# Layer 0 pipeline: longer lag between scores and turned scores, whole projections per step, row maxima signalled per head pair, and constant rows written in two portions at start-up

A Trainium2 kernel in raw Bass, reviewed for correctness before it was run.

## The reference

~~~python
import numpy as np
import jax
import jax.numpy as jnp
def _softmax(x, axis=-1):
    return jax.nn.softmax(x, axis=axis)
def _gelu(x):
    return jax.nn.gelu(x, approximate=True)
def _silu(x):
    return jax.nn.silu(x)
def _sigmoid(x):
    return jax.nn.sigmoid(x)
def _layernorm(x, axis=-1, eps=1e-05):
    m = jnp.mean(x, axis=axis, keepdims=True)
    v = jnp.var(x, axis=axis, keepdims=True)
    return (x - m) / jnp.sqrt(v + eps)
def _scatter_add(tgt, idx, src, axis=0):
    return tgt.at[idx].add(src)
def _segment_sum(src, seg, n):
    return jax.ops.segment_sum(src, seg, n)
kernel_name = 'mk_xattn_seq_d2_seqx_r4_780fea'
def setup_inputs(seed: int=0):
    np.random.seed(seed)
    _w = jnp.asarray
    def _rec_inputs():
        import jax
        import jax.numpy as jnp
        _rk = jax.random.key(seed)
        x = -0.0002928 + 1 * jax.random.normal(jax.random.fold_in(_rk, 1), (8, 256, 512), jnp.float32)
        _lenS = 256 - jax.random.randint(jax.random.fold_in(_rk, 7), (8,), 0, max(1, 256 // 4) + 1, jnp.int32)
        _lenS2 = 256 - jax.random.randint(jax.random.fold_in(_rk, 8), (8,), 0, max(1, 256 // 4) + 1, jnp.int32)
        _ctx_2048P = jax.random.normal(jax.random.fold_in(_rk, 12), (8, 16, 512), jnp.float32)
        _ctx_2048c = jax.random.dirichlet(jax.random.fold_in(_rk, 512), 0.3 * jnp.ones((16,), jnp.float32), (8, 256))
        _ctx_2048t = jnp.einsum('bsk,bkd->bsd', _ctx_2048c, _ctx_2048P)
        _ctx_2048t = _ctx_2048t * jax.lax.rsqrt(jnp.mean(jnp.square(_ctx_2048t)) + 1e-12) * 0.953939
        ctx_2048 = -1.39393e-06 + 0.999914 * (_ctx_2048t + 0.3 * jax.random.normal(jax.random.fold_in(_rk, 612), (8, 256, 512), jnp.float32))
        _validS = jnp.arange(256)[None, :] < _lenS[:, None]
        _validS2 = jnp.arange(256)[None, :] < _lenS2[:, None]
        _causal = jnp.tril(jnp.ones((256, 256), dtype=bool))
        mask_Bx1x2048_bf1 = jnp.ones((8, 1, 512), dtype=bool)
        mask_1x1xSxS2_fc1 = jnp.where(jnp.broadcast_to(_validS2[0:1, None, None, :], (1, 1, 256, 256)), 1.0, 0.0).astype(jnp.float32)
        mask_Bx1xSxS2_ff1 = jnp.where(jnp.ones((8, 1, 256, 256), dtype=bool), 1.0, 0.0).astype(jnp.float32)
        return (x, ctx_2048, mask_Bx1x2048_bf1, mask_1x1xSxS2_fc1, mask_Bx1xSxS2_ff1)
    x, ctx_2048, mask_Bx1x2048_bf1, mask_1x1xSxS2_fc1, mask_Bx1xSxS2_ff1 = _rec_inputs()
    def _L0_xattn_setup():
        import jax, jax.numpy as jnp
        import numpy as np
        import math
        N_HEADS = 16
        EPS = 1e-05
        def _masked_instance_norm(x, mask):
            m = mask.astype(x.dtype)
            x = x * m
            n_valid = jnp.sum(m, axis=-1, keepdims=True)
            mean = jnp.sum(x, axis=-1, keepdims=True) / n_valid
            var = jnp.sum(x * x, axis=-1, keepdims=True) / n_valid - mean * mean
            x = (x - mean) / jnp.sqrt(jax.nn.relu(var) + EPS)
            return x * m
        key = jax.random.key(seed)
        ks = jax.random.split(key, 8)
        bs, c, t1, t2 = (2, 256, 512, 512)
        s = 1.0 / math.sqrt(c)
        return {'x': jax.random.normal(ks[0], (bs, c, t1), jnp.float32), 'mask': jnp.ones((bs, 1, t1), jnp.bool_), 'kv': jax.random.normal(ks[1], (bs, c, t2), jnp.float32), 'kv_mask': jnp.ones((bs, 1, t2), jnp.bool_), 'Wq': jax.random.normal(ks[2], (c, c), jnp.float32) * s, 'bq': jnp.zeros((c,), jnp.float32), 'Wk': jax.random.normal(ks[3], (c, c), jnp.float32) * s, 'bk': jnp.zeros((c,), jnp.float32), 'Wv': jax.random.normal(ks[4], (c, c), jnp.float32) * s, 'bv': jnp.zeros((c,), jnp.float32)}
    _L0_xattn_all = _L0_xattn_setup()
    _L0_xattn_in = {k: v for k, v in _L0_xattn_all.items() if k in ('Wq', 'bq', 'Wk', 'bk', 'Wv', 'bv')}
    del _L0_xattn_all
    def _L1_xattn_setup():
        import jax, jax.numpy as jnp
        import numpy as np
        H = 512
        NH = 16
        HD = H // NH
        EPS = 1e-05
        def gelu(x):
            return 0.5 * x * (1.0 + jnp.tanh(0.7978845608028654 * x * (1.0 + 0.044715 * x * x)))
        def layernorm(x, scale, bias):
            m = jnp.mean(x, axis=-1, keepdims=True)
            v = jnp.mean(jnp.square(x - m), axis=-1, keepdims=True)
            return (x - m) * jax.lax.rsqrt(v + EPS) * scale + bias
        def split_heads(x):
            b, s, _ = x.shape
            return x.reshape(b, s, NH, HD).transpose(0, 2, 1, 3)
        def merge_heads(x):
            b, nh, s, hd = x.shape
            return x.transpose(0, 2, 1, 3).reshape(b, s, nh * hd)
        def attention(q, k, v, mask):
            scores = jnp.einsum('bhqd,bhkd->bhqk', q, k) / jnp.sqrt(jnp.float32(HD))
            scores = scores * mask - 10000.0 * (1.0 - mask)
            probs = jax.nn.softmax(scores, axis=-1)
            return jnp.einsum('bhqk,bhkd->bhqd', probs, v)
        key = jax.random.key(seed)
        ks = jax.random.split(key, 16)
        b, s, t = (2, 256, 256)
        w = lambda k, i, o: jax.random.normal(k, (i, o), jnp.float32) * 0.02
        inp = {'hidden_states': jax.random.normal(ks[0], (b, s, H), jnp.float32), 'encoder_states': jax.random.normal(ks[1], (b, t, H), jnp.float32), 'ltor_mask': jnp.tril(jnp.ones((1, 1, s, s), jnp.float32)), 'cross_mask': jnp.ones((b, 1, s, t), jnp.float32), 'ln1_s': jnp.ones((H,), jnp.float32), 'ln1_b': jnp.zeros((H,), jnp.float32), 'w_qkv': w(ks[2], H, 3 * H), 'b_qkv': jnp.zeros((3 * H,), jnp.float32), 'w_ao': w(ks[3], H, H), 'b_ao': jnp.zeros((H,), jnp.float32), 'ln2_s': jnp.ones((H,), jnp.float32), 'ln2_b': jnp.zeros((H,), jnp.float32), 'w_q': w(ks[4], H, H), 'b_q': jnp.zeros((H,), jnp.float32), 'w_kv': w(ks[5], H, 2 * H), 'b_kv': jnp.zeros((2 * H,), jnp.float32), 'w_co': w(ks[6], H, H), 'b_co': jnp.zeros((H,), jnp.float32), 'ln3_s': jnp.ones((H,), jnp.float32), 'ln3_b': jnp.zeros((H,), jnp.float32), 'w1': w(ks[7], H, 4 * H), 'b1': jnp.zeros((4 * H,), jnp.float32), 'w2': w(ks[8], 4 * H, H), 'b2': jnp.zeros((H,), jnp.float32)}
        return inp
    _L1_xattn_all = _L1_xattn_setup()
    _L1_xattn_in = {k: v for k, v in _L1_xattn_all.items() if k in ('ln1_s', 'ln1_b', 'w_qkv', 'b_qkv', 'w_ao', 'b_ao', 'ln2_s', 'ln2_b', 'w_q', 'b_q', 'w_kv', 'b_kv', 'w_co', 'b_co', 'ln3_s', 'ln3_b', 'w1', 'b1', 'w2', 'b2')}
    del _L1_xattn_all
    return {'x': x, 'ctx_2048': ctx_2048, 'mask_Bx1x2048_bf1': mask_Bx1x2048_bf1, 'mask_1x1xSxS2_fc1': mask_1x1xSxS2_fc1, 'mask_Bx1xSxS2_ff1': mask_Bx1xSxS2_ff1, 'L0_xattn_Wq': _L0_xattn_in['Wq'], 'L0_xattn_bq': _L0_xattn_in['bq'], 'L0_xattn_Wk': _L0_xattn_in['Wk'], 'L0_xattn_bk': _L0_xattn_in['bk'], 'L0_xattn_Wv': _L0_xattn_in['Wv'], 'L0_xattn_bv': _L0_xattn_in['bv'], 'L1_xattn_ln1_s': _L1_xattn_in['ln1_s'], 'L1_xattn_ln1_b': _L1_xattn_in['ln1_b'], 'L1_xattn_w_qkv': _L1_xattn_in['w_qkv'], 'L1_xattn_b_qkv': _L1_xattn_in['b_qkv'], 'L1_xattn_w_ao': _L1_xattn_in['w_ao'], 'L1_xattn_b_ao': _L1_xattn_in['b_ao'], 'L1_xattn_ln2_s': _L1_xattn_in['ln2_s'], 'L1_xattn_ln2_b': _L1_xattn_in['ln2_b'], 'L1_xattn_w_q': _L1_xattn_in['w_q'], 'L1_xattn_b_q': _L1_xattn_in['b_q'], 'L1_xattn_w_kv': _L1_xattn_in['w_kv'], 'L1_xattn_b_kv': _L1_xattn_in['b_kv'], 'L1_xattn_w_co': _L1_xattn_in['w_co'], 'L1_xattn_b_co': _L1_xattn_in['b_co'], 'L1_xattn_ln3_s': _L1_xattn_in['ln3_s'], 'L1_xattn_ln3_b': _L1_xattn_in['ln3_b'], 'L1_xattn_w1': _L1_xattn_in['w1'], 'L1_xattn_b1': _L1_xattn_in['b1'], 'L1_xattn_w2': _L1_xattn_in['w2'], 'L1_xattn_b2': _L1_xattn_in['b2']}
def reference(x, ctx_2048, mask_Bx1x2048_bf1, mask_1x1xSxS2_fc1, mask_Bx1xSxS2_ff1, L0_xattn_Wq, L0_xattn_bq, L0_xattn_Wk, L0_xattn_bk, L0_xattn_Wv, L0_xattn_bv, L1_xattn_ln1_s, L1_xattn_ln1_b, L1_xattn_w_qkv, L1_xattn_b_qkv, L1_xattn_w_ao, L1_xattn_b_ao, L1_xattn_ln2_s, L1_xattn_ln2_b, L1_xattn_w_q, L1_xattn_b_q, L1_xattn_w_kv, L1_xattn_b_kv, L1_xattn_w_co, L1_xattn_b_co, L1_xattn_ln3_s, L1_xattn_ln3_b, L1_xattn_w1, L1_xattn_b1, L1_xattn_w2, L1_xattn_b2):
    import jax
    import jax.numpy as jnp
    def _L0_xattn_ref(x, mask, kv, kv_mask, Wq, bq, Wk, bk, Wv, bv):
        import jax, jax.numpy as jnp
        import numpy as np
        import math
        N_HEADS = 16
        EPS = 1e-05
        def _masked_instance_norm(x, mask):
            m = mask.astype(x.dtype)
            x = x * m
            n_valid = jnp.sum(m, axis=-1, keepdims=True)
            mean = jnp.sum(x, axis=-1, keepdims=True) / n_valid
            var = jnp.sum(x * x, axis=-1, keepdims=True) / n_valid - mean * mean
            x = (x - mean) / jnp.sqrt(jax.nn.relu(var) + EPS)
            return x * m
        bs, c, t1 = x.shape
        h = N_HEADS
        d = c // h
        scale = 1.0 / math.sqrt(d)
        q = jnp.einsum('oc,bct->bot', Wq, x) + bq[None, :, None]
        k = jnp.einsum('oc,bct->bot', Wk, kv) + bk[None, :, None]
        v = jnp.einsum('oc,bct->bot', Wv, kv) + bv[None, :, None]
        q = q.reshape(bs, h, d, t1).transpose(0, 1, 3, 2)
        k = k.reshape(bs, h, d, -1)
        v = v.reshape(bs, h, d, -1).transpose(0, 1, 3, 2)
        attn = jnp.einsum('bhqd,bhdk->bhqk', q * scale, k)
        attn = jnp.where(kv_mask[:, :, None, :], attn, -jnp.inf)
        attn = jax.nn.softmax(attn, axis=-1)
        mean = jnp.einsum('bhqk,bhkd->bhqd', attn, v)
        ex2 = jnp.einsum('bhqk,bhkd->bhqd', attn, v * v)
        std = jnp.sqrt(jax.nn.relu(ex2 - mean * mean))
        mean = mean.transpose(0, 1, 3, 2).reshape(bs, c, t1)
        std = std.transpose(0, 1, 3, 2).reshape(bs, c, t1)
        xn = _masked_instance_norm(x, mask)
        out = (xn * std + mean) * mask.astype(x.dtype)
        return out
    def _L1_xattn_ref(hidden_states, encoder_states, ltor_mask, cross_mask, ln1_s, ln1_b, w_qkv, b_qkv, w_ao, b_ao, ln2_s, ln2_b, w_q, b_q, w_kv, b_kv, w_co, b_co, ln3_s, ln3_b, w1, b1, w2, b2):
        import jax, jax.numpy as jnp
        import numpy as np
        H = 512
        NH = 16
        HD = H // NH
        EPS = 1e-05
        def gelu(x):
            return 0.5 * x * (1.0 + jnp.tanh(0.7978845608028654 * x * (1.0 + 0.044715 * x * x)))
        def layernorm(x, scale, bias):
            m = jnp.mean(x, axis=-1, keepdims=True)
            v = jnp.mean(jnp.square(x - m), axis=-1, keepdims=True)
            return (x - m) * jax.lax.rsqrt(v + EPS) * scale + bias
        def split_heads(x):
            b, s, _ = x.shape
            return x.reshape(b, s, NH, HD).transpose(0, 2, 1, 3)
        def merge_heads(x):
            b, nh, s, hd = x.shape
            return x.transpose(0, 2, 1, 3).reshape(b, s, nh * hd)
        def attention(q, k, v, mask):
            scores = jnp.einsum('bhqd,bhkd->bhqk', q, k) / jnp.sqrt(jnp.float32(HD))
            scores = scores * mask - 10000.0 * (1.0 - mask)
            probs = jax.nn.softmax(scores, axis=-1)
            return jnp.einsum('bhqk,bhkd->bhqd', probs, v)
        ln_out = layernorm(hidden_states, ln1_s, ln1_b)
        qkv = ln_out @ w_qkv + b_qkv
        q, k, v = jnp.split(qkv, 3, axis=-1)
        ctx = merge_heads(attention(split_heads(q), split_heads(k), split_heads(v), ltor_mask))
        attn_out = ctx @ w_ao + b_ao
        x = hidden_states + attn_out
        ln_out = layernorm(x, ln2_s, ln2_b)
        q = ln_out @ w_q + b_q
        kv = encoder_states @ w_kv + b_kv
        k, v = jnp.split(kv, 2, axis=-1)
        ctx = merge_heads(attention(split_heads(q), split_heads(k), split_heads(v), cross_mask))
        cross_out = ctx @ w_co + b_co
        x = x + cross_out
        ln_out = layernorm(x, ln3_s, ln3_b)
        mlp_out = gelu(ln_out @ w1 + b1) @ w2 + b2
        return x + mlp_out
    x = _L0_xattn_ref(x, mask_Bx1x2048_bf1, ctx_2048, mask_Bx1x2048_bf1, L0_xattn_Wq, L0_xattn_bq, L0_xattn_Wk, L0_xattn_bk, L0_xattn_Wv, L0_xattn_bv)
    x = _L1_xattn_ref(x, ctx_2048, mask_1x1xSxS2_fc1, mask_Bx1xSxS2_ff1, L1_xattn_ln1_s, L1_xattn_ln1_b, L1_xattn_w_qkv, L1_xattn_b_qkv, L1_xattn_w_ao, L1_xattn_b_ao, L1_xattn_ln2_s, L1_xattn_ln2_b, L1_xattn_w_q, L1_xattn_b_q, L1_xattn_w_kv, L1_xattn_b_kv, L1_xattn_w_co, L1_xattn_b_co, L1_xattn_ln3_s, L1_xattn_ln3_b, L1_xattn_w1, L1_xattn_b1, L1_xattn_w2, L1_xattn_b2)
    return x
_drawn_inputs = setup_inputs
def setup_inputs(seed=0):
    import zlib
    import numpy as np
    out = dict(_drawn_inputs(seed))
    spreads = {'L0_xattn_bq': (0.0, 0.1),
     'L0_xattn_bk': (0.0, 2.0),
     'L0_xattn_bv': (0.0, 0.1),
     'L1_xattn_ln1_s': (1.0, 0.6),
     'L1_xattn_ln1_b': (0.0, 0.422),
     'L1_xattn_b_qkv': (0.0, 0.1),
     'L1_xattn_b_ao': (0.0, 0.1),
     'L1_xattn_ln2_s': (1.0, 0.6),
     'L1_xattn_ln2_b': (0.0, 2.0),
     'L1_xattn_b_q': (0.0, 2.0),
     'L1_xattn_b_kv': (0.0, 0.1),
     'L1_xattn_b_co': (0.0, 0.1),
     'L1_xattn_ln3_s': (1.0, 0.2),
     'L1_xattn_ln3_b': (0.0, 0.374),
     'L1_xattn_b1': (0.0, 0.1),
     'L1_xattn_b2': (0.0, 0.1)}
    factors = {'L1_xattn_w_q': 64.0}
    for name, (base, spread) in spreads.items():
        noise = np.random.default_rng([zlib.crc32(name.encode()), seed]).standard_normal(out[name].shape)
        drawn = base * np.exp(spread * noise) if base else spread * noise
        out[name] = jnp.asarray(drawn.astype(out[name].dtype))
    for name, factor in factors.items():
        out[name] = (out[name] * factor).astype(out[name].dtype)
    return out
~~~

## The kernel before

This version passed the check below.

Parts that the change does not touch are left out, as marked.

~~~python
from contextlib import ExitStack
import numpy as np
import concourse.bass as bass
from concourse import mybir
F32 = mybir.dt.float32
F32R = mybir.dt.float32r
U8 = mybir.dt.uint8
I32 = mybir.dt.int32
ALU = mybir.AluOpType
ACT = mybir.ActivationFunctionType
AX = mybir.AxisListType.X
P = 128
NB = 8
S = 256
D = 512
NH = 16
SB = S // P
DC = D // P
HG = 4
NG = NH // HG
QD = P // HG
HD0 = S // NH
HD1 = D // NH
FF = 4 * D
FC = FF // P
EPS = 1e-5
FAR = 1.0e30
OFF = 10000.0
NEVER = 3.0e38
ROOT_GUESS = 0x5F3759DF
DMA = 16
ONE_AT, FAR_AT, FAR_OFF = range(3)
ROWS = 64
CONST = 32
# ... lines 35 to 47 left out
def inverse_root_step(eng, links, part, var, y, u):
# ... lines 49 to 51 left out
    if part == 0:
        linked(eng.tensor_scalar(y.bitcast(I32), var.bitcast(I32), 1, None, ALU.logical_shift_right))
        linked(eng.tensor_scalar(y.bitcast(I32), y.bitcast(I32), -1, ROOT_GUESS, ALU.mult, ALU.add))
    else:
        linked(eng.tensor_tensor(u, y, y, ALU.mult))
        linked(eng.scalar_tensor_tensor(out=u, in0=u, scalar=-0.5, in1=var, op0=ALU.mult, op1=ALU.mult))
        linked(eng.scalar_tensor_tensor(out=var if part == 3 else y, in0=u, scalar=1.5, in1=y, op0=ALU.add, op1=ALU.mult))
def layer0(nc, d, g):
    GROUPS = NB * NG
    PAIRS = GROUPS // 2
    LAG = 12
    RING, PROBS, OUTS = 4, 4, 3
    FINISH = 5
    X, ident, row, moments, ps = g["X"], g["ident"], g["row"], g["moments"], g["ps"]
    z, x_mean, x_var, six, two = g["z0"], g["x_mean"], g["x_var"], g["six"], g["two"]
    SC, ST, VB, MB = 0, 4, 6, 7
    LAST = NB - 1
    def turn_step(w):
        return 1 if w < GROUPS else 2
    def items_at(w, s):
        if s in (2, 3, 5, 6) and w % 2 == 0 and w // 2 + 1 < PAIRS:
            return [("q" if s < 4 else "k", w // 2 + 1, ((s + 1) % 3,))]
        if s == turn_step(w) and 0 <= w - 1 < GROUPS:
            return [("turn", w - 1, (0, 1))]
        if s == 6 and w % 4 == 3 and w + 1 < GROUPS:
            return [("v", (w + 1) // 2, (0, 1))]
        if s == 6 and w % 4 == 1 and w < GROUPS:
            return [("v", w // 4 * 2 + 1, (0, 1))]
        if s == 4 and w == 0:
            return [("v", 0, (0, 1))]
        return []
# ... lines 83 to 85 left out
    with ExitStack() as ctx:
        def sb(name, shape, dt=F32):
            return ctx.enter_context(nc.sbuf_tensor(name, shape, dt))
        def sem(name):
            return g["whole"].enter_context(nc.semaphore("l0_" + name))
        std_a = sb("std_a", [P, SB, D])
        mean_a = sb("mean_a", [P, SB, D])
        mean_in = [None, sb("mean_in1", [P, SB, D])]
        second = [None, sb("second1", [P, SB, D])]
        rz = sb("rz", [P, SB, D])
        mask = [None, sb("mask1", [P, D]), None]
        v_out = sb("v_out", [P, OUTS, D])
        mask[0] = sb("mask0", [P, D])
        with nc.sbuf_tensor("w_lo0", [P, SB, 3 * S], F32R) as w_lo0:
# ... lines 100 to 102 left out
        m_in = sb("m_in", [P, NB, D], U8)
        far = sb("far", [P, D])
        mask[2] = sb("mask2", [P, D])
        ring = sb("ring", [P, RING, 4, D], F32R)
# ... lines 107 to 109 left out
        shares_of = sb("shares_of", [P, 2, 2, D], F32R)
        scrap = sb("scrap", [P, D])
        b0 = sb("b0", [P, 2, SB])
        bv0 = sb("bv0", [P, S])
        ident_r = sb("ident_r", [P, P], F32R)
        nmax = sb("nmax", [P, 2, DC, HG])
        wide = sb("wide", [P, DC, P], F32R)
        top = sb("top", [P, 2, D], F32R)
        v = sb("v", [P, DC, NH, 4 * HD0])
        prob = sb("prob", [P, PROBS, 2, D])
        sums = sb("sums", [P, NB, 3, SB])
# ... lines 121 to 124 left out
        wq, wk, wv = (w0[:, :, S * k:S * (k + 1)] for k in range(3))
        wide_tops = wide[:, :, 0:2 * HG].rearrange("p j (h e) -> p j h e", e=2)
        s_set = sem("set")
        s_wk, s_wq, s_wv = sem("wk"), sem("wq"), sem("wv")
        s_ident = sem("ident")
        s_first_bits = sem("first_bits")
        s_first_c, s_first_x = sem("first_c"), sem("first_x")
# ... lines 132 to 137 left out
        s_load = [sem(f"load{k}") for k in range(2)]
        s_bits = sem("bits")
        s_zero = sem("zero")
        s_const = sem("const")
        s_one = sem("one")
        s_far_out = sem("far_out")
        s_first_out = {name: sem("first_out_" + name) for name in "qk"}
        s_first_in = [sem(f"first_in{p}") for p in range(2)]
        s_out = {name: sem("rows_" + name) for name in "qk"}
        s_top = sem("top")
        s_ring = {name: [sem(f"ring_{name}{k}") for k in range(RING)] for name in "qk"}
        s_score = sem("score")
        s_max = sem("max")
        s_hi = sem("hi")
        s_wide = sem("wide")
        s_st = sem("st")
        s_exp = sem("exp")
        s_pv = sem("pv")
        s_item = sem("item")
# ... lines 157 to 166 left out
        s_mask = sem("mask")
        s_far = sem("far")
        s_masked = sem("masked")
        s_stat = sem("stat")
# ... lines 171 to 201 left out
        def rows_of(i):
            return slice(ROWS * i, ROWS * (i + 1))
        g["gates"] = {
            "loads": [(s_big, 5 * DMA)],
            "q weights": [(s_wself[0], DMA)],
            "k weights": [(s_wself[1], DMA)],
            "v weights": [(s_wself[2], DMA)],
            "turn before last": [(s_free, freed("turn", GROUPS - 2))],
            "last turn": [(s_free, freed("turn", GROUPS - 1))],
            "maxima": [(s_max, 8 * GROUPS)],
            "turned but one": [(s_st, 8 * (GROUPS - 1))],
# ... lines 213 to 218 left out
    def sync(eng, lead):
# ... lines 220 to 222 left out
        def regroup(n):
# ... lines 224 to 227 left out
            for k in range(2):
                head = HG * G + 2 * p + k
                at = HD0 * (head % (NH // 2))
                base = 2 * QD * k
                eng.dma_start(d["sums0"][b % 2, head:head + 1, :], v_out[base + 2 * HD0:base + 2 * HD0 + 1, n % OUTS, :])\
                   .then_inc(s_re[n % OUTS], DMA)
                for j, dst in enumerate((mean_in, second)):
                    eng.dma_start(dst[b % 2][at:at + HD0, G // 2, :], v_out[base + HD0 * j:base + HD0 * (j + 1), n % OUTS, :])\
                       .then_inc(s_re[n % OUTS], DMA)
        def constants_out(k, src, done):
            for i in range(2):
                eng.dma_start(d["rows0"][k].rearrange("s p (i r) t -> i r (s p) t", i=2)[i, CONST:CONST + HD0],
                              src[ROWS * i + CONST:ROWS * i + CONST + HD0, None, :].broadcast_to([HD0, 2 * RING, D]))\
                   .then_inc(done, DMA)
        def far_out(b):
            eng.wait_ge(s_far, b + 1)
            if b:
                for n in range(max(NG * (b - 1), 1), NG * b):
                    eng.wait_ge(s_ring["k"][n % RING], loads_of(n) * DMA)
                if b == 1:
                    for p in range(2):
                        eng.wait_ge(s_first_in[p], 2 * DMA)
            constants_out(1, far, s_far_out)
        def rows_out(name, m, slots=(0, 1)):
            k, at = "qk".index(name), slice(2 * m % RING + slots[0], 2 * m % RING + slots[-1] + 1)
            eng.wait_ge(s_high[name], m + 1)
            taken(eng, name, m)
            for n in range(2 * m - RING, 2 * m - RING + 2):
                if n == 0:
                    for p in range(2):
                        eng.wait_ge(s_first_in[p], 2 * DMA)
                elif n > 0:
                    eng.wait_ge(s_ring[name][n % RING], loads_of(n) * DMA)
            src = shares_of[ROWS * slots[0]:ROWS * (slots[-1] + 1), k, :, :]
            for part, row in ((0, 0), (0, 48), (1, 16)) if name == "q" else ((0, 0), (0, 16), (1, 48)):
                eng.dma_start(d["rows0"][k, at].rearrange("s p (i r) t -> (s p i) r t", r=ROWS)[:, row:row + HD0, :],
                              src[:, part, :].bitcast(F32))\
                   .then_inc((s_first_out if m == 0 and slots == (0,) else s_out)[name], DMA)
        def constants_written(name, n):
            if name == "q":
                eng.wait_ge(s_const, 2 * DMA)
            else:
                eng.wait_ge(s_far_out, 2 * DMA * (n // NG + 1))
        def first_rows_in(name, p):
            k = "qk".index(name)
            eng.wait_ge(s_first_out[name], 3 * DMA)
            constants_written(name, 0)
            eng.dma_start(ring[:, 0, 2 * k + p, :].bitcast(F32), d["rows0"][k, 0, p]).then_inc(s_first_in[p], DMA)
        def rows_in(name, n):
            k = "qk".index(name)
            written(eng, name, n // 2)
            constants_written(name, n)
            if n >= RING:
                eng.wait_ge(s_st, 8 * (n - RING) + 8)
            eng.dma_start(ring[:, n % RING, 2 * k:2 * k + 2, :].bitcast(F32),
                          d["rows0"][k, n % RING].rearrange("p r t -> r p t"))\
               .then_inc(s_ring[name][n % RING], DMA)
        def tops_in(n):
            taken(eng, "turn", n)
            for h in range(HG):
                at = ROWS * (h % 2) + CONST + 1
                eng.dma_start(q_rows[at:at + 2, n % RING, h // 2, :].bitcast(F32),
                              top[2 * h:2 * h + 2, n % 2, :].bitcast(F32)).then_inc(s_top, DMA)
        bits = d["mask0"].rearrange("b o t -> o b t").broadcast_to([P, NB, D])
        eng.dma_start(c_in[:, 0, :, :], d["ctx"][0].rearrange("(h p) t -> p h t", p=P)).then_inc(s_first_c, DMA)
        eng.dma_start(w0[:, :, S:2 * S], d["w0"][:, :, S:2 * S]).then_inc(s_wk, DMA)
        eng.dma_start(X[:, 0, :, :], d["x"][0].rearrange("(h p) t -> p h t", p=P)).then_inc(s_first_x, DMA)
        eng.dma_start(w0[:, :, 0:S], d["w0"][:, :, 0:S]).then_inc(s_wq, DMA)
        eng.wait_ge(s_one, 1)
        constants_out(0, scrap, s_const)
        far_out(0)
        rows_out("k", 0, (0,))
        rows_out("q", 0, (0,))
        for p in range(2):
            first_rows_in("k", p)
            first_rows_in("q", p)
        eng.dma_start(ident[:], d["ident"]).then_inc(s_ident, DMA)
        eng.dma_start(w0[:, :, 2 * S:], d["w0"][:, :, 2 * S:]).then_inc(s_wv, DMA)
        eng.dma_start(bv0[:], d["bv0"]).then_inc(s_wv, DMA)
        rows_out("k", 0, (1,))
        rows_out("q", 0, (1,))
        rows_in("k", 1)
        rows_in("q", 1)
        eng.dma_start(m_in[:, 1:, :], bits[:, 1:, :]).then_inc(s_bits, DMA)
        load(1)
        for dst, src in ((g["gb"][:], d["gb"]), (g["b_feat"][:], d["b_feat"]), (g["b1"][:], d["b1"]),
                         (g["b_self"][:, 0:1, :], d["b_row"][:, 0:1, :]),
                         (g["mask_self"][:], d["mask_self"][0].rearrange("a (j p) k -> p (a j) k", p=P))):
            eng.dma_start(dst, src).then_inc(s_big, DMA)
        def shares_in(b):
            for k in range(OUTS):
                eng.wait_ge(s_re[k], regrouped(2 * NG * (b + 1) - 1, k))
            eng.dma_start(z[:], d["sums0"][b % 2].rearrange("h (a e) -> (h a) e", a=P // NH)).then_inc(s_z, DMA)
        def shares_out(b):
            eng.wait_ge(s_rz, b + 1)
            eng.dma_start(d["shares0"][b % 2].rearrange("h (a e) -> (h a) e", a=P // NH), z[:]).then_inc(s_rd, DMA)
            if b:
                eng.wait_ge(s_fin, FINISH * (b - 1) + 2)
            eng.wait_ge(s_rd, (b + 1) * DMA)
            for c in range(SB):
                eng.dma_start(rz[:, c, :], d["shares0"][b % 2, NH // 2 * c:NH // 2 * (c + 1), None, :]
                              .broadcast_to([NH // 2, HD0, D])).then_inc(s_rw, DMA)
        for w in range(GROUPS + 3):
            n, b, ahead = w - 2, w // NG - 1, w // 2 + 1
            if w % NG == 2 and b >= 0:
                shares_in(b)
            if 0 <= n < GROUPS:
                regroup(2 * n)
            if 0 <= w - 1 < GROUPS:
                tops_in(w - 1)
            lead(w, False)
            if w % NG == 2 and b >= 0:
                shares_out(b)
            if w % NG == 2 and b + 2 < NB:
                far_out(b + 2)
            if w % 2 and ahead < PAIRS:
                rows_out("k", ahead)
                rows_in("q", 2 * ahead)
                rows_in("k", 2 * ahead)
# ... lines 347 to 349 left out
            if 0 <= n < GROUPS:
                regroup(2 * n + 1)
            if w % 2 and ahead < PAIRS:
                rows_in("q", 2 * ahead + 1)
                rows_in("k", 2 * ahead + 1)
            if w % 2 == 0 and ahead < PAIRS:
                rows_out("q", ahead)
            if w == GROUPS - 2:
                made(eng, "k", PAIRS - 1)
                for k in range(3):
                    eng.dma_start(g["w_raw"][:, :, D * k:D * (k + 1)], d["w_self"][:, :, D * k:D * (k + 1)])\
                       .then_inc(s_wself[k], DMA)
            lead(w, True)
    def tensor(eng, lead):
        def item(name, n, parts=(0, 1)):
# ... lines 365 to 375 left out
            if name in "qk":
                col = slice(P * half, P * (half + 1))
                if b == 0:
                    if half == 0 and 0 in parts:
                        eng.wait_ge(s_first_x if name == "q" else s_first_c, DMA)
                    for c in parts:
                        src = X[:, 0, c, :] if name == "q" else c_in[:, 0, c, :]
                        mm = eng.matmul(bank, (wq if name == "q" else wk)[:, c, col], src,
                                        start=(c == 0), stop=(c == SB - 1))
                else:
                    k = "qk".index(name)
                    rests, src = ((s_xl, (x_hi, x_lo)), (s_cl, (c_hi, c_lo)))[k]
                    for c in parts:
                        if n == 2:
# ... lines 390 to 392 left out
                        for i, (a, z_) in enumerate(((0, 0), (0, 1), (1, 0))):
                            mm = eng.matmul(bank, w_terms[k][a][:, c, col], src[z_][:, c, :],
                                            start=(c == 0 and i == 0), stop=(c == SB - 1 and i == 2))
            elif name == "v":
# ... lines 397 to 424 left out
        def weighted(M):
# ... lines 426 to 432 left out
            for k in range(2):
                mm = eng.matmul(ps[2 * QD * k:2 * QD * (k + 1), VB, :], v[:, c, HG * G + 2 * p + k, :],
                                prob[:, M % PROBS, k, :], start=(c == 0), stop=(c == DC - 1))
            mm.then_inc(s_pv, 1)
# ... lines 437 to 444 left out
        for w in range(GROUPS + 2):
            for s in range(8):
                N = 8 * w + s
                M = N - LAG
                if w < GROUPS:
                    if w == 0 and s in (0, 4):
                        eng.wait_ge(s_first_in[s // 4], 2 * DMA)
                    if w and s == 0:
                        landed(eng, w)
                    if N >= 2:
                        eng.wait_ge(s_max, N - 1)
                    scores(N)
                if N < LAG:
                    busy((0, 0, 3, 2, 0, 8, 0, 7, 0, 0, 1, 1)[N], VB, k_rows[:, 0, 0, :])
                if 0 <= M < 8 * GROUPS:
                    if M % 8 == 0:
                        eng.wait_ge(s_top, HG * DMA * (M // 8 + 1))
                    if M:
                        eng.wait_ge(s_exp, M)
                    turned(M)
                if 0 <= M - 1 < 8 * GROUPS:
                    weighted(M - 1)
                lead(w, s, False)
                for x in items_at(w, s):
                    item(*x)
                lead(w, s, True)
    def vector(eng, lead):
# ... lines 472 to 506 left out
        def values(n):
# ... lines 508 to 511 left out
            half = slice(NH // 2 * hf, NH // 2 * (hf + 1))
            eng.tensor_tensor(v[:, :, half, 0:HD0],
                              ps[:, MB, :].rearrange("p (c h e) -> p c h e", c=DC, e=HD0),
                              bv0[:, P * hf:P * (hf + 1)].rearrange("p (h e) -> p h e", e=HD0)[:, None, :, :]
                              .broadcast_to([P, DC, NH // 2, HD0]), ALU.add).then_inc(s_free, 1)
        def masked_x(b, h):
            if h == 0:
                made(eng, "q", 2 * b + 1)
                eng.tensor_reduce(cnt[:, b, 0:1], mask[b % 3][:], AX, ALU.add)
            eng.tensor_tensor_reduce(X[:, b, h, :], X[:, b, h, :], mask[b % 3][:], 1.0, 0.0, ALU.mult, ALU.add,
                                     sums[:, b, 0, h:h + 1]).then_inc(links.sem, 1)
            eng.wait_ge(links.sem, links.after())
        def squares_of_x(b, h):
            if b == 0 and h == 0:
                eng.wait_ge(s_const, 2 * DMA)
            eng.tensor_tensor_reduce(scrap[:], X[:, b, h, :], X[:, b, h, :], 1.0, 0.0,
                                     ALU.mult, ALU.add, sums[:, b, 1, h:h + 1]).then_inc(links.sem, 1)
            eng.wait_ge(links.sem, links.after())
        def moments_of_x(b):
            eng.reciprocal(cnt[:, b, 1:2], cnt[:, b, 0:1]).then_inc(links.sem, 1)
            eng.wait_ge(links.sem, links.after())
            eng.tensor_scalar(x_mean[:, b, :], sums[:, b, 0, :], cnt[:, b, 1:2], None, ALU.mult).then_inc(links.sem, 1)
            eng.wait_ge(links.sem, links.after())
            eng.tensor_scalar(x_var[:, b, :], sums[:, b, 1, :], cnt[:, b, 1:2], None, ALU.mult).then_inc(links.sem, 1)
            eng.wait_ge(links.sem, links.after())
            eng.tensor_tensor(sums[:, b, 2, :], x_mean[:, b, :], x_mean[:, b, :], ALU.mult).then_inc(links.sem, 1)
# ... lines 538 to 544 left out
        def positive_variance(b):
            eng.wait_ge(s_fin, FINISH * b + 3)
            eng.tensor_scalar(std_a[:], std_a[:], 0.0, None, ALU.max).then_inc(s_relu, 1)
        def normal_x(b):
            eng.wait_ge(s_root, b + 1)
# ... lines 550 to 555 left out
        def last_mask(b, h):
# ... lines 557 to 562 left out
            eng.wait_ge(links.sem, links.after())
            eng.tensor_scalar(moments[:, b, h, :], two[:], 1.0, None, ALU.mult)
        eng.memset(v[:, :, :, 2 * HD0:4 * HD0], 1.0).then_inc(s_ones, 1)
        eng.wait_ge(s_set, 2 * DMA)
        rest_of("k", 0)
        rest_of("q", 0)
        eng.wait_ge(s_ident, DMA)
        eng.tensor_copy(ident_r[:], ident[:])
        for w in range(GROUPS + 2):
            for s in range(8):
                if w < GROUPS:
                    maxima(8 * w + s)
                if w % 2 == 0 and s in (4, 7) and w // 2 + 1 < PAIRS:
                    rest_of("q" if s == 4 else "k", w // 2 + 1)
                if w == 1 and s in (2, 3):
# ... lines 578 to 643 left out
    def scalar(eng, lead):
        def exponentials(M):
            eng.wait_ge(s_st, M + 1)
            if M >= PROBS:
                eng.wait_ge(s_pv, M - PROBS + 1)
            eng.activation(prob[:, M % PROBS, :, :], ps[:, ST:ST + 2, :], ACT.Exp,
                           scale=float(HD0) ** -0.5).then_inc(s_exp, 1)
        def masks(b):
            eng.wait_ge(s_bits if b else s_first_bits, DMA)
            if b >= 3:
                eng.wait_ge(s_masked, SB * (b - 2))
            eng.activation(mask[b % 3][:], m_in[:, b, :], ACT.Copy).then_inc(s_mask, 1)
            if b:
                eng.wait_ge(s_far_out, 2 * DMA * b)
            eng.wait_ge(s_mask, b + 1)
            eng.activation(far[:], mask[b % 3][:], ACT.Identity, bias=row[:, FAR_OFF:FAR_OFF + 1],
                           scale=row[:, FAR_AT:FAR_AT + 1]).then_inc(s_far, 1)
        def high_of(name, m):
            k = "qk".index(name)
            made(eng, name, m)
            if m:
                written(eng, name, m - 1)
            eng.activation(shares_of[:, k, 0, :], bank_of(name, m), ACT.Identity, bias=b0[:, k, m % 2:m % 2 + 1])\
               .then_inc(s_high[name], 1)
        def take_turn(n):
            made(eng, "turn", n)
            if n >= 2:
                eng.wait_ge(s_top, HG * DMA * (n - 1))
            eng.activation(top[0:2 * HG, n % 2, :], ps[0:2 * HG, MB, :], ACT.Copy).then_inc(s_free, 1)
        def take_values(n):
            eng.wait_ge(s_pv, 4 * n + 4)
            if n >= OUTS:
                eng.wait_ge(s_re[n % OUTS], n // OUTS * 6 * DMA)
            eng.activation(v_out[:, n % OUTS, :], ps[:, VB, :], ACT.Copy).then_inc(s_vout, 1)
        def high_x(b):
            arrived(eng, b)
            made(eng, "q", 2 * b - 1)
# ... lines 681 to 695 left out
        eng.dma_start(b0[:], d["b0"]).then_inc(s_set, DMA)
        eng.dma_start(m_in[:, 0:1, :], d["mask0"].rearrange("b o t -> o b t").broadcast_to([P, NB, D])[:, 0:1, :])\
           .then_inc(s_first_bits, DMA)
        eng.wait_ge(s_set, 2 * DMA)
        eng.activation(loaded[:], b0[:, 0, 0:1], ACT.Identity)
        eng.wait_ge(s_zero, 1)
        eng.activation(scrap[:], wide[:].rearrange("p j c -> p (j c)").bitcast(F32), ACT.Identity,
                       bias=row[:, ONE_AT:ONE_AT + 1]).then_inc(s_one, 1)
        masks(0)
        high_of("k", 0)
        high_of("q", 0)
        for w in range(GROUPS + 2):
            b = w // NG
            for s in range(8):
                M = 8 * w + s - LAG
                if w % 2 == 0 and s in (4, 7) and w // 2 + 1 < PAIRS:
                    high_of("q" if s == 4 else "k", w // 2 + 1)
                if 0 <= M < 8 * GROUPS:
                    exponentials(M)
                if s == 6 and w % NG == 1 and b + 1 < NB:
                    masks(b + 1)
                if s in (0, 4) and 0 <= w - 2 < GROUPS:
                    take_values(2 * (w - 2) + s // 4)
                if s == turn_step(w) and 0 <= w - 1 < GROUPS:
                    take_turn(w - 1)
                if w == 1 and s in (0, 1):
                    high_weights(s)
                if w % NG == 1 and b + 1 < NB:
                    if s == 2:
                        high_x(b + 1)
                    if s == 4:
# ... lines 727 to 742 left out
    def gpsimd(eng):
        def squares(n):
            taken(eng, "v", n)
            half = slice(NH // 2 * (n % 2), NH // 2 * (n % 2 + 1))
            vv = v[:, :, half, 0:HD0]
            eng.tensor_tensor(v[:, :, half, HD0:2 * HD0], vv, vv, ALU.mult).then_inc(s_sq, 1)
        def by_halves(out, a, b, op):
            for h in range(SB):
# ... lines 751 to 795 left out
def attention(nc, d, g):
    STEPS, UNITS, RUNS = 16, 8, 2 * NB
    X, ident, moments, rstd, ps = g["X"], g["ident"], g["moments"], g["rstd"], g["ps"]
    SC, PT, OB, IB, TB = 0, 2, 4, 7, 6
    SCALE = float(HD1) ** -0.5
    AHEAD = [("q", 0), ("k", 0), ("q", 1), ("k", 1), ("v", 0), ("v", 1)]
    ROLES = ("q", "k", "v", "out")
    TERMS = ((0, 0), (0, 1), (1, 0))
    UNREAD = {(3, 11): 9}
    def item_at(run, m):
# ... lines 806 to 810 left out
        if m in at and run + 1 < RUNS:
            return at[m] + (run + 1,)
        return None
    G0 = NB * NG
    LOTS = [(None, (0, 0, 5)), (3, (0, 5, 7)), (5, (0, 7, 8), (1, 0, 4)), (9, (1, 4, 8)), (13, (2, 0, 5)),
            (None, (2, 5, 8))]
    FIRST = {2: ((2, 0),), 3: ((2, 1),), 4: ((2, 2),), 5: ((2, 3),), 13: ((3, 0),), 14: ((3, 1),), 15: ((3, 2), (3, 3))}
    CROSS = {1: ((2, 0), (2, 1)), 2: ((2, 2), (2, 3)), 3: ((0, 0), (0, 1)), 5: ((0, 2), (0, 3)),
             6: ((1, 0), (1, 1)), 7: ((1, 2), (1, 3))}
    PLACE = ((0, 1, 2, 3), (1, 2, 0, 3))
    LATER = {9: ((3, 0),), 10: ((3, 1),), 11: ((3, 2),), 12: ((3, 3),)}
# ... lines 822 to 827 left out
    with ExitStack() as ctx:
        def sb(name, shape, dt=F32):
            return ctx.enter_context(nc.sbuf_tensor("at_" + name, shape, dt))
        def sem(name):
            return g["whole"].enter_context(nc.semaphore("at_" + name))
        c_hi = sb("c_hi", [P, DC, S], F32R)
        with nc.sbuf_tensor("at_c_raw", [P, DC, S], F32) as c_raw:
# ... lines 835 to 846 left out
        off = sb("off", [P, SB, S])
        stacks = {(name, n): sb(f"{name}_stack{n}", [3 * QD, HG, 2, S], F32R) for n in range(2) for name in "qk"}
        w_hi = [sb(f"w{name}_hi", [P, DC, D], F32R) for name in ROLES[:3]]
        with nc.sbuf_tensor("at_wo_raw", [P, DC, D], F32) as wo_raw:
# ... lines 851 to 856 left out
        prob = sb("prob", [P, 2, 2, S])
        probT = sb("probT", [P, 2, HG, SB, P])
        z = sb("z", [P, 2, SB, HG])
        rz = sb("rz", [P, SB, HG])
        rz_cols = sb("rz_cols", [P, SB, HG, QD])
        rz_wide = sb("rz_wide", [P, S])
        h_raw = sb("h_raw", [P, 2, S])
# ... lines 864 to 902 left out
        g["gates"].update({
            "projected": [(s_item, number["k", 1, RUNS - 1] + 1)],
            "stacked": [(sems[name, n], parts * HG * DMA * RUNS) for sems, parts in ((s_stack, 2), (s_third, 1))
                        for name in "qk" for n in range(2)],
            "values used": [(s_pv, UNITS * (RUNS - 1))],
# ... lines 908 to 917 left out
        def gate(eng, name):
            for last, value in g["gates"][name]:
                eng.wait_ge(last, value)
        def out_bank(run, n):
            return ps[:, OB + n if run == RUNS - 1 else IB, :]
        def weights(k, role):
            if role == 3:
                return (wo_hi, wo_lo, wo_raw)[k][:]
            if k == 0:
                return w_hi[role][:]
            return (None, g["w_lo"], g["w_raw"])[k][:, :, D * role:D * (role + 1)]
        def raw_context(b):
            return c_raw[:] if b < 2 else g["b_self"][:].rearrange("p n (a s) -> p (n a) s", s=S)
# ... lines 931 to 941 left out
        def stack(eng, run, name, n, parts):
            k = 0 if name == "q" else 1
            eng.wait_ge(s_lo, 4 * run + 2 * n + k + 1)
            dst, done = stacks[name, n], (s_third if parts == (2,) else s_stack)[name, n]
            if run == 0:
                gate(eng, "turned scores" if n else "turned but one")
            for a in parts:
                src = ((high, low, high) if name == "q" else (high, high, low))[a]
                for h in range(HG):
                    eng.dma_start(dst[QD * a:QD * (a + 1), h, :, :].bitcast(F32),
                                  src[QD * h:QD * (h + 1), k, :, :].bitcast(F32)).then_inc(done, DMA)
        def stacked(eng, run, name, n):
            eng.wait_ge(s_stack[name, n], 2 * HG * DMA * (run + 1))
            eng.wait_ge(s_third[name, n], HG * DMA * (run + 1))
    def sync(eng):
        def load_mask(b):
# ... lines 958 to 989 left out
    def tensor(eng):
# ... lines 991 to 999 left out
        def turn(run, m):
# ... lines 1001 to 1004 left out
            for i in range(2):
                for c in range(SB):
                    k = SB * i + c
                    mm = eng.transpose(ps[:, PT + m % 2, P * k:P * (k + 1)], prob[:, m % 2, i, P * c:P * (c + 1)],
                                       ident[:])
            mm.then_inc(s_turn, 1)
        def pv(run, u):
# ... lines 1012 to 1017 left out
            for c in range(SB):
                for k in range(HG):
                    mm = eng.matmul(ps[QD * k:QD * (k + 1), OB + T % 2, P * j:P * (j + 1)],
                                    v[:, run % 2, c, QD * (HG * T + k):QD * (HG * T + k + 1)], probT[:, u % 2, k, c, :],
                                    start=(c == 0), stop=(c == SB - 1))
            mm.then_inc(s_pv, 1)
        def item(name, n, run, parts=(0, 1)):
# ... lines 1025 to 1038 left out
            if name == "out":
                if n == 0 and 1 in parts:
                    eng.wait_ge(s_hlo, NG * run + 4)
                src = (h_hi, h_lo)
            else:
                src = (x_hi, x_lo) if name == "q" or run < NB else (c_hi, c_lo)
            w = weights(0, role), weights(1, role), weights(2, role)
            whole = run == 0 and name != "out"
            if name in "qk":
                for T in parts:
                    out, col = bank[:, S * T:S * (T + 1)], slice(P * (2 * n + T), P * (2 * n + T + 1))
                    for c in range(DC):
# ... lines 1051 to 1054 left out
                        for k, (a, z_) in enumerate(TERMS):
                            mm = eng.matmul(out, w[a][:, c, col], src[z_][:, c, :],
                                            start=(c == 0 and k == 0), stop=(c == DC - 1 and k == 2))
            else:
                for c in range(DC // 2 * parts[0], DC // 2 * (parts[-1] + 1)):
# ... lines 1060 to 1064 left out
                    for k, (z_, a) in enumerate(TERMS):
                        mm = eng.matmul(bank, src[z_][:, c, rows], w[a][:, c, :],
                                        start=(c == 0 and k == 0), stop=(c == DC - 1 and k == 2))
            if 1 in parts:
                mm.then_inc(s_item, 1)
        def turn_x(run, n):
# ... lines 1071 to 1073 left out
            elif run == 0:
                gate(eng, "turn before last")
            elif run == 1:
                gate(eng, "values out")
            for c in range(2):
                for s in range(SB):
                    mm = eng.transpose(ps[:, TB if run else IB, S * c + P * s:S * c + P * (s + 1)],
                                       xn[:, s, P * (2 * n + c):P * (2 * n + c + 1)], ident[:])
            mm.then_inc(s_turned, 1)
        def turn_sums(run, T):
# ... lines 1084 to 1088 left out
            for j in range(SB):
                mm = eng.transpose(ps[:, TB, P * j:P * (j + 1)],
                                   rz_cols[:, j, :, :].rearrange("p h e -> p (h e)"), ident[:])
            mm.then_inc(s_sums, 1)
        def lead(w, s, after):
# ... lines 1094 to 1102 left out
            if step == 3:
                gate(eng, "last turn")
                gate(eng, "k weights")
            if step == 9:
# ... lines 1107 to 1155 left out
    def vector(eng):
# ... lines 1157 to 1163 left out
        def maxima(run, m):
            i, j, at = m % 2, m // 2 % 2, STEPS * run + m
            eng.wait_ge(s_score, at + 1)
            eng.scalar_tensor_tensor(out=t[:, i, :, :], in0=ps[:, SC + i, :].rearrange("p (h k) -> p h k", h=2), scalar=-SCALE,
                                     in1=masks[mask_of(run)][:, j, :][:, None, :].broadcast_to([P, 2, S]),
                                     op0=ALU.mult, op1=ALU.mult).then_inc(s_t, 1)
            eng.wait_ge(s_t, at + 1)
# ... lines 1171 to 1174 left out
        def variances(n):
            for layer, first, last in LOTS[n][1:]:
                eng.tensor_scalar(rstd[:, layer, first:last, :], moments[:, first:last, :, 1], EPS, None, ALU.add)\
                   .then_inc(links.sem, 1)
                eng.wait_ge(links.sem, links.after())
# ... lines 1180 to 1341 left out
    def scalar(eng):
# ... lines 1343 to 1399 left out
        def widen(run, T):
            eng.wait_ge(s_rz, NG * run + T + 1)
            if T or run:
                eng.wait_ge(s_sums, NG * run + T)
            eng.activation(rz_cols[:], rz[:][:, :, :, None].broadcast_to([P, SB, HG, QD]), ACT.Copy).then_inc(s_cols, 1)
        def take_spread(run, T):
            eng.wait_ge(s_sums, NG * run + T + 1)
# ... lines 1407 to 1485 left out
def mlp(nc, d, g):
    X, ident, moments, rstd, ps = g["X"], g["ident"], g["moments"], g["rstd"][:, 2, :, :], g["ps"]
    NI = FC // 2
    RING = 2
    TURNS = (3, 6)
    BIASED, BY_POOL = 5, 8
    UNITS = [(0,), (1, 2), (3, 4), (5, 6), (7,)]
    HIDDEN, YB, FIRST_X, LATER_X = (7, 0), 2, 7, (6, 1)
    EARLY, MIDDLE1, MIDDLE2 = 6, 9, 10
    with ExitStack() as ctx:
        def sb(name, shape, dt=F32):
            return ctx.enter_context(nc.sbuf_tensor("mlp_" + name, shape, dt))
        def sem(name):
            return g["whole"].enter_context(nc.semaphore("mlp_" + name))
        w_of = [{}, {}]
        def pad(shape):
            sb(f"pad{len(pads)}", shape)
            pads.append(shape)
        def shares(k, first, last):
            for n in range(first, last):
                w_of[k][n] = [sb(f"w{k}_{part}{n}", [P, D], F32R) for part in ("hi", "lo")]
# ... lines 1507 to 1511 left out
        with nc.sbuf_tensor("mlp_pair_hi", [P, DC, 2, S], F32R) as pair_hi:
# ... lines 1513 to 1519 left out
        with nc.sbuf_tensor("mlp_pair_lo", [P, DC, 2, S], F32R) as pair_lo:
# ... lines 1521 to 1553 left out
        def gate(eng, name):
            for last, value in g["gates"][name]:
                eng.wait_ge(last, value)
        def w1(part, n):
            return w_of[0][n][part][:].rearrange("p (c m) -> p c m", c=DC)
# ... lines 1559 to 1844 left out
def build(nc, d):
    with ExitStack() as ctx:
        g = {"whole": ctx}
        g["ps"] = ctx.enter_context(nc.psum_tensor("ps", [P, 8, 512], F32))
        def keep(until, name, shape, dt=F32):
            g[name] = until.enter_context(nc.sbuf_tensor(name, shape, dt))
# ... lines 1851 to 1909 left out
def kernel(**inputs):
# ... lines 1911 to 1952 left out
    d = {name: nc.dram_tensor("in_" + name, x.shape, mybir.dt.from_np(x.dtype), kind="ExternalInput").ap()
         for name, x in arrays.items()}
    d["sums0"] = nc.dram_tensor("sums0", (2, NH, D), F32, kind="Internal").ap()
    d["rows0"] = nc.dram_tensor("rows0", (2, 4, 2, P, D), F32, kind="Internal").ap()
    d["shares0"] = nc.dram_tensor("shares0", (2, NH, D), F32, kind="Internal").ap()
    d["out"] = nc.dram_tensor("out", (NB, S, D), F32, kind="ExternalOutput").ap()
# ... lines 1959 to 1962 left out
~~~

## The change

The change moves layer 0's second pass one step further behind its first (`LAG = 13`). The q and k projections run as whole items at steps 3 and 6. The row maxima get one semaphore per head pair, so the first pair's turned scores need not wait for the second pair's DMAs. At start-up only ring slot 0 of the constant rows is written before the first scores; slots 1 to 3 follow, and `ident` is loaded after them. `tops_in` moves to the head of each sync trip, and `take_values` moves to steps 1 and 5 to match the new lag.

~~~diff
--- before.py
+++ after.py
@@ -58,9 +58,9 @@
         linked(eng.scalar_tensor_tensor(out=var if part == 3 else y, in0=u, scalar=1.5, in1=y, op0=ALU.add, op1=ALU.mult))
 def layer0(nc, d, g):
     GROUPS = NB * NG
     PAIRS = GROUPS // 2
-    LAG = 12
+    LAG = 13
     RING, PROBS, OUTS = 4, 4, 3
     FINISH = 5
     X, ident, row, moments, ps = g["X"], g["ident"], g["row"], g["moments"], g["ps"]
     z, x_mean, x_var, six, two = g["z0"], g["x_mean"], g["x_var"], g["six"], g["two"]
@@ -68,10 +68,10 @@
     LAST = NB - 1
     def turn_step(w):
         return 1 if w < GROUPS else 2
     def items_at(w, s):
-        if s in (2, 3, 5, 6) and w % 2 == 0 and w // 2 + 1 < PAIRS:
-            return [("q" if s < 4 else "k", w // 2 + 1, ((s + 1) % 3,))]
+        if s in (3, 6) and w % 2 == 0 and w // 2 + 1 < PAIRS:
+            return [("q" if s == 3 else "k", w // 2 + 1, (0, 1))]
         if s == turn_step(w) and 0 <= w - 1 < GROUPS:
             return [("turn", w - 1, (0, 1))]
         if s == 6 and w % 4 == 3 and w + 1 < GROUPS:
             return [("v", (w + 1) // 2, (0, 1))]
@@ -143,9 +143,9 @@
         s_far_out = sem("far_out")
         s_first_out = {name: sem("first_out_" + name) for name in "qk"}
         s_first_in = [sem(f"first_in{p}") for p in range(2)]
         s_out = {name: sem("rows_" + name) for name in "qk"}
-        s_top = sem("top")
+        s_top = [sem(f"top{p}") for p in range(2)]
         s_ring = {name: [sem(f"ring_{name}{k}") for k in range(RING)] for name in "qk"}
         s_score = sem("score")
         s_max = sem("max")
         s_hi = sem("hi")
@@ -233,22 +233,22 @@
                    .then_inc(s_re[n % OUTS], DMA)
                 for j, dst in enumerate((mean_in, second)):
                     eng.dma_start(dst[b % 2][at:at + HD0, G // 2, :], v_out[base + HD0 * j:base + HD0 * (j + 1), n % OUTS, :])\
                        .then_inc(s_re[n % OUTS], DMA)
-        def constants_out(k, src, done):
+        def constants_out(k, src, done, first, last):
             for i in range(2):
-                eng.dma_start(d["rows0"][k].rearrange("s p (i r) t -> i r (s p) t", i=2)[i, CONST:CONST + HD0],
-                              src[ROWS * i + CONST:ROWS * i + CONST + HD0, None, :].broadcast_to([HD0, 2 * RING, D]))\
-                   .then_inc(done, DMA)
+                eng.dma_start(d["rows0"][k, first:last].rearrange("s p (i r) t -> i r (s p) t", i=2)[i, CONST:CONST + HD0],
+                              src[ROWS * i + CONST:ROWS * i + CONST + HD0, None, :]
+                              .broadcast_to([HD0, 2 * (last - first), D])).then_inc(done, DMA)
         def far_out(b):
             eng.wait_ge(s_far, b + 1)
             if b:
                 for n in range(max(NG * (b - 1), 1), NG * b):
                     eng.wait_ge(s_ring["k"][n % RING], loads_of(n) * DMA)
                 if b == 1:
                     for p in range(2):
                         eng.wait_ge(s_first_in[p], 2 * DMA)
-            constants_out(1, far, s_far_out)
+            constants_out(1, far, s_far_out, 0, RING if b else 1)
         def rows_out(name, m, slots=(0, 1)):
             k, at = "qk".index(name), slice(2 * m % RING + slots[0], 2 * m % RING + slots[-1] + 1)
             eng.wait_ge(s_high[name], m + 1)
             taken(eng, name, m)
@@ -264,11 +264,11 @@
                               src[:, part, :].bitcast(F32))\
                    .then_inc((s_first_out if m == 0 and slots == (0,) else s_out)[name], DMA)
         def constants_written(name, n):
             if name == "q":
-                eng.wait_ge(s_const, 2 * DMA)
+                eng.wait_ge(s_const, 2 * DMA * (2 if n else 1))
             else:
-                eng.wait_ge(s_far_out, 2 * DMA * (n // NG + 1))
+                eng.wait_ge(s_far_out, 2 * DMA * (n // NG + (2 if n else 1)))
         def first_rows_in(name, p):
             k = "qk".index(name)
             eng.wait_ge(s_first_out[name], 3 * DMA)
             constants_written(name, 0)
@@ -286,27 +286,29 @@
             taken(eng, "turn", n)
             for h in range(HG):
                 at = ROWS * (h % 2) + CONST + 1
                 eng.dma_start(q_rows[at:at + 2, n % RING, h // 2, :].bitcast(F32),
-                              top[2 * h:2 * h + 2, n % 2, :].bitcast(F32)).then_inc(s_top, DMA)
+                              top[2 * h:2 * h + 2, n % 2, :].bitcast(F32)).then_inc(s_top[h // 2], DMA)
         bits = d["mask0"].rearrange("b o t -> o b t").broadcast_to([P, NB, D])
         eng.dma_start(c_in[:, 0, :, :], d["ctx"][0].rearrange("(h p) t -> p h t", p=P)).then_inc(s_first_c, DMA)
         eng.dma_start(w0[:, :, S:2 * S], d["w0"][:, :, S:2 * S]).then_inc(s_wk, DMA)
         eng.dma_start(X[:, 0, :, :], d["x"][0].rearrange("(h p) t -> p h t", p=P)).then_inc(s_first_x, DMA)
         eng.dma_start(w0[:, :, 0:S], d["w0"][:, :, 0:S]).then_inc(s_wq, DMA)
         eng.wait_ge(s_one, 1)
-        constants_out(0, scrap, s_const)
+        constants_out(0, scrap, s_const, 0, 1)
         far_out(0)
         rows_out("k", 0, (0,))
         rows_out("q", 0, (0,))
         for p in range(2):
             first_rows_in("k", p)
             first_rows_in("q", p)
-        eng.dma_start(ident[:], d["ident"]).then_inc(s_ident, DMA)
+        constants_out(0, scrap, s_const, 1, RING)
+        constants_out(1, far, s_far_out, 1, RING)
+        rows_out("k", 0, (1,))
+        rows_out("q", 0, (1,))
         eng.dma_start(w0[:, :, 2 * S:], d["w0"][:, :, 2 * S:]).then_inc(s_wv, DMA)
         eng.dma_start(bv0[:], d["bv0"]).then_inc(s_wv, DMA)
-        rows_out("k", 0, (1,))
-        rows_out("q", 0, (1,))
+        eng.dma_start(ident[:], d["ident"]).then_inc(s_ident, DMA)
         rows_in("k", 1)
         rows_in("q", 1)
         eng.dma_start(m_in[:, 1:, :], bits[:, 1:, :]).then_inc(s_bits, DMA)
         load(1)
@@ -328,14 +330,14 @@
                 eng.dma_start(rz[:, c, :], d["shares0"][b % 2, NH // 2 * c:NH // 2 * (c + 1), None, :]
                               .broadcast_to([NH // 2, HD0, D])).then_inc(s_rw, DMA)
         for w in range(GROUPS + 3):
             n, b, ahead = w - 2, w // NG - 1, w // 2 + 1
+            if 0 <= w - 1 < GROUPS:
+                tops_in(w - 1)
             if w % NG == 2 and b >= 0:
                 shares_in(b)
             if 0 <= n < GROUPS:
                 regroup(2 * n)
-            if 0 <= w - 1 < GROUPS:
-                tops_in(w - 1)
             lead(w, False)
             if w % NG == 2 and b >= 0:
                 shares_out(b)
             if w % NG == 2 and b + 2 < NB:
@@ -453,13 +455,13 @@
                         landed(eng, w)
                     if N >= 2:
                         eng.wait_ge(s_max, N - 1)
                     scores(N)
-                if N < LAG:
+                if N < 12:
                     busy((0, 0, 3, 2, 0, 8, 0, 7, 0, 0, 1, 1)[N], VB, k_rows[:, 0, 0, :])
                 if 0 <= M < 8 * GROUPS:
-                    if M % 8 == 0:
-                        eng.wait_ge(s_top, HG * DMA * (M // 8 + 1))
+                    if M % 4 == 0:
+                        eng.wait_ge(s_top[M % 8 // 4], 2 * DMA * (M // 8 + 1))
                     if M:
                         eng.wait_ge(s_exp, M)
                     turned(M)
                 if 0 <= M - 1 < 8 * GROUPS:
@@ -522,9 +524,9 @@
                                      sums[:, b, 0, h:h + 1]).then_inc(links.sem, 1)
             eng.wait_ge(links.sem, links.after())
         def squares_of_x(b, h):
             if b == 0 and h == 0:
-                eng.wait_ge(s_const, 2 * DMA)
+                eng.wait_ge(s_const, 4 * DMA)
             eng.tensor_tensor_reduce(scrap[:], X[:, b, h, :], X[:, b, h, :], 1.0, 0.0,
                                      ALU.mult, ALU.add, sums[:, b, 1, h:h + 1]).then_inc(links.sem, 1)
             eng.wait_ge(links.sem, links.after())
         def moments_of_x(b):
@@ -653,9 +655,9 @@
             if b >= 3:
                 eng.wait_ge(s_masked, SB * (b - 2))
             eng.activation(mask[b % 3][:], m_in[:, b, :], ACT.Copy).then_inc(s_mask, 1)
             if b:
-                eng.wait_ge(s_far_out, 2 * DMA * b)
+                eng.wait_ge(s_far_out, 2 * DMA * (b + 1))
             eng.wait_ge(s_mask, b + 1)
             eng.activation(far[:], mask[b % 3][:], ACT.Identity, bias=row[:, FAR_OFF:FAR_OFF + 1],
                            scale=row[:, FAR_AT:FAR_AT + 1]).then_inc(s_far, 1)
         def high_of(name, m):
@@ -667,9 +669,10 @@
                .then_inc(s_high[name], 1)
         def take_turn(n):
             made(eng, "turn", n)
             if n >= 2:
-                eng.wait_ge(s_top, HG * DMA * (n - 1))
+                for p in range(2):
+                    eng.wait_ge(s_top[p], 2 * DMA * (n - 1))
             eng.activation(top[0:2 * HG, n % 2, :], ps[0:2 * HG, MB, :], ACT.Copy).then_inc(s_free, 1)
         def take_values(n):
             eng.wait_ge(s_pv, 4 * n + 4)
             if n >= OUTS:
@@ -713,9 +716,9 @@
                 if 0 <= M < 8 * GROUPS:
                     exponentials(M)
                 if s == 6 and w % NG == 1 and b + 1 < NB:
                     masks(b + 1)
-                if s in (0, 4) and 0 <= w - 2 < GROUPS:
+                if s in (1, 5) and 0 <= w - 2 < GROUPS:
                     take_values(2 * (w - 2) + s // 4)
                 if s == turn_step(w) and 0 <= w - 1 < GROUPS:
                     take_turn(w - 1)
                 if w == 1 and s in (0, 1):
~~~

## The check

The check is the build for the chip, then a run in the instruction-level simulator with its race detector on. The run must end, and the outputs must be finite and agree with the reference within bounds. The ways it can end:

A. it passes
B. a data race: two accesses to the same memory (SBUF, PSUM or DRAM) that nothing orders, a PSUM bank conflict among them
C. a semaphore race: a wait that different increments can meet, or an increment or clear that is not ordered with a wait and can change what the wait sees
D. deadlock or hang: instructions wait on each other for ever, whether the build finds the cycle, the simulator stops, or the run times out
E. NaN or inf turns up in an output or on the way
F. wrong values: finite, but they differ from the reference by more than the check allows
G. a read of memory that was never written or still holds another tile's data, or an access out of bounds
H. the build refuses the kernel: no space, an operand or instruction that the hardware rules do not allow, or a check of the builder such as low-precision accumulation
I. the chip stops the program with an error

## The review, before the run

**Split `s_top`.** `tops_in(n)` issues four DMAs, two per `h // 2`, so each semaphore gains `2 * DMA` per group. Tensor waits `2 * DMA * (M // 8 + 1)` at `M % 4 == 0`, on index `M % 8 // 4`; counts match.

Increments of group n+1 must not meet group n's wait. The second-pair wait, M = 8n+4, falls at N = 8n+17, which is w = n+2, s = 1. The turn item n+1 is issued in that same step, but after `turned(M)`. So `tops_in(n+1)` cannot start before both waits for group n have passed. This is the tightest spot, and it holds.

`take_turn(n)` waits for `2 * DMA * (n - 1)` on both semaphores. That is the end of group n-2, the last user of `top[.., n % 2, ..]`.

**Ring slots.** `rows_in` waits `s_st` at `8 * (n - RING) + 8`. Those turned scores already waited for both halves of the tops, so the refill cannot overtake a tops DMA.

**Constant rows in DRAM.** `s_far_out` reaches 2·DMA after slot 0, 4·DMA after slots 1–3, then 2·DMA·(b+2) after `far_out(b)`. `constants_written` asks 2·DMA for n = 0, 4·DMA for n = 1..3 and 6·DMA for n = 4..7; all agree.

The second portion is issued after `first_rows_in` has waited for the first, so no wait is ambiguous. `masks(b)` waits `2 * DMA * (b + 1)` before rewriting `far`. That covers both portions at b = 1. `squares_of_x` waits `4 * DMA` before overwriting `scrap`.

Rows 32–47 of each 64-row half are disjoint from the rows `rows_out` writes. The sliced shape [16, 2·(last−first), 512] equals the broadcast source.

**VB bank and `v_out`.** `weighted(8(w-2)+3)` runs at N = 8w+1, and `take_values(2(w-2))` now sits at s = 1; the second half sits at s = 5. `s // 4` still gives 0 and 1. The last `weighted` is at N = 8·GROUPS+13, inside `range(GROUPS + 2)`. The `s_re` wait concerns regroup n-3, issued in trip w-2 or w-1.

**MB bank.** Completion order is unchanged: turn, q, (v at w = 0), k, or turn, v. `turn` and `v` already used parts (0, 1), so the accumulation and the single `s_item` increment work for a whole item. Scalar and vector consume at steps 4 and 7, after tensor's 3 and 6.

**`busy`.** The tuple has 12 entries and the test is now `N < 12`. N = 12 simply has neither filler nor turned scores.

**Deadlock.** `tops_in(w-1)` now precedes `shares_in` and `regroup(2n)`. Its chain is take_turn at (w, 1), then tensor (w, 1), then maxima of group w-1. `take_values(2(w-2))` on that path needs only earlier regroups. A cycle needs vector to wait for `s_z` before producing the wide maxima of group w-1. That code is not shown, but `shares_out` waited for `s_rz` after `tops_in` in the old order too, which suggests the reciprocal comes later.

`rows_in("q", w+2)` needs `s_st` at (w, 4), and nothing before that step needs a later sync instruction.

At start-up, vector blocks on `s_ident`. The sync instructions ahead of it need only `rest_of("k", 0)` and `rest_of("q", 0)`, which vector issues first.

**Overlap with attention.** The gates compare semaphore values, not steps, so a one-step shift does not change the counts they ask for. It could hang if a `lead` step needs `s_st` or `s_vout` one step too early. The visible steps (3: "last turn", which is made at step 2) are safe. Hidden `lead` code deserves the least trust, along with any hidden gate using old totals of `s_far_out` or `s_top`.

**Numerics, shapes, space.** The arithmetic is unchanged and no SBUF is added. One semaphore is added; the Trainium skill's overview page gives 256 per core, and the visible lists look well below that.

Chances: A 76, B 6, C 4, D 9, E 1, F 1, G 1, H 2, I 0.

Forecast: A.

## The result

The version passed the check. It also gave the right result on a Trainium2 chip.

## Which parts matter

Each of these was run through the same check:

- the change without its part at lines 304 to 332 (from `eng.dma_start(ident[:], d["ident"]).then_inc(s_ident, DMA)`) of the kernel before: deadlocked ("DeadlockException: Deadlock detected! / simulate(): machine quiescent with 13 timeline(s) still parked — deadlock: /   core 0 I-100: parked on SemWait { wait: SyncWait { sync_type: semaphore, id: 126, ant_name: Some("l0_far_out"), wait_mode: sem_ge_imm, wait_value: Some(64), wait_reg: None }, receive_overhead_ns: 0 }")

## Why

**Constant rows in two portions.** Before the change, one `far_out(0)` filled all ring slots in DRAM. Now `constants_out(1, far, s_far_out, 0, RING if b else 1)` fills only slot 0 at b = 0, and `constants_out(1, far, s_far_out, 1, RING)` fills slots 1 to 3.

With `DMA = 16`, `s_far_out` goes 32, 64, then 96 after `far_out(1)`. The readers ask `2 * DMA * (n // NG + (2 if n else 1))`, which is 32 for n = 0, 64 for n = 1 to 3 and 96 for n = 4 to 7. The counts meet exactly.

The run with a part left out confirms that the raised waits need this portion. Without the region that holds the second portion, the simulator stopped on `l0_far_out` with `wait_value: Some(64)`.

- In code order on the sync queue, `rows_in("k", 1)` stands before the loop and waits for 64.
- The next increment after `far_out(0)` is `far_out(1)`, in trip w = 2 of `for w in range(GROUPS + 3)`, later on the same queue.
- `far_out(1)` also waits for `s_far` at 2, from `masks(1)`, which itself waits `2 * DMA * (b + 1)` = 64.

So 32 could never become 64. The message does not name the engine of I-100; both sync and scalar hold a wait for 64.

**No wait met by the wrong portion.** Both `first_rows_in` kinds wait for the first portion (32) on the queue that later issues the second. If the second were issued first, increments of both portions could add up to 32 with slot 0 incomplete (not run).

**Source buffers.** `masks(1)` waits 64 before it rewrites `far`, and `squares_of_x` waits `4 * DMA` before it overwrites `scrap`. With the old values, these two waits would no longer cover the second portion's reads. Whether another chain of waits would still hold the overwrites back depends partly on lines that are left out (not run).

**Row maxima per pair.** `tops_in` adds `2 * DMA` to each `s_top` entry per group. Tensor waits `2 * DMA * (M // 8 + 1)` at M = 8n and 8n + 4. With `LAG = 13`, M = 8n + 4 falls in step 1 of w = n + 2, the step that issues turn n + 1 (step 2 once w reaches GROUPS). `turned(M)` comes before the items there, so `tops_in(n + 1)` starts only after both waits of group n. This also makes the sum in `take_turn` unambiguous. An item issued before that wait would let two groups' increments mix (not run).

**Steps moved with the lag.** The fourth `weighted` of the first half, M = 8(w − 2) + 3, runs in step 1. `take_values` moved from 0 and 4 to 1 and 5, and `s // 4` still gives 0 and 1. `take_values` at step 1 precedes `take_turn` on scalar, and tensor issues that `weighted` before the turn, so the two queues agree. `busy` is bounded by `N < 12`, the length of its tuple; the old `N < LAG` would have indexed a thirteenth entry (not run).

**`ident` loaded later.** Vector waits for `s_ident` before its loop. As far as the printed code shows, what the sync work now ahead of that load needs from vector is `rest_of("k", 0)` and `rest_of("q", 0)`, which vector issues before the wait.

**Not settled.** The left-out run stopped on a wait that sync meets before its main loop, so it says nothing about the move of `tops_in`. The lag, the split semaphore, the whole projections and the moved steps were not taken out one at a time. The `lead` code and some waits are not printed.

## On a chip

The version gave the right result on a Trainium2 chip, but that run does not show every DMA timing. The Trainium skill's page "DMA: Bandwidth & Descriptors" says that the engines of one DMA finish independently and that two DMAs in flight on one semaphore can fill each other's count. Here the wait for the whole first portion stands before the second is issued, and the later waits ask for the full counts.

## The review in hindsight

The forecast of A was right. The deciding step was counting `s_far_out` with values: "2·DMA after slot 0, 4·DMA after slots 1–3", set against `constants_written` and `masks(b)`. The left-out run stopped on exactly that 4·DMA value, 64, so the second portion has to supply this count. The observation that the second portion is issued after `first_rows_in` has waited for the first also closed the case of mixed increments.

The step for `s_top` was sound too: it placed M = 8n + 4 at w = n + 2, s = 1, and noted that `turned(M)` precedes the turn item there. The argument about `s_z` and `shares_out` was an inference about lines that are left out, and the review marked it so. No real flaw shows in the parts that the runs can judge.

## What to carry to other kernels

When one transfer is split into portions on the same semaphore, recount every later wait on it, including those that guard reuse of the source buffer, and find the instruction that supplies each raised value and check that it does not itself stand behind the waiter, in the same queue or through other waits. A raised wait without its extra increments can stop the kernel, as the left-out run showed. Where a wait must mean that the first portion alone has landed, check that the second is issued after that wait or after another wait for the same count, or has its own semaphore, since DMAs in flight together can fill each other's counts.
